# A change to a kernel

A Trainium2 kernel in raw Bass. Each change is traced through the code before it is run; then its result is given, and at the end why.

## The inputs

From the reference program:

~~~python
kernel_name = 'mk_gps_d2_gnn_r8_df8da5'
~~~

The reference program's inputs, by name, type and shape:

~~~text
x: float32 [1250, 512]
src: int32 [20000]
dst: int32 [20000]
L0_gnn_Wl0: float32 [512, 512]
L0_gnn_bl0: float32 [512]
L0_gnn_Wr0: float32 [512, 512]
L0_gnn_Wl1: float32 [512, 512]
L0_gnn_bl1: float32 [512]
L0_gnn_Wr1: float32 [512, 512]
L0_mix_w_qkv: float32 [1536, 512]
L0_mix_w_proj: float32 [512, 512]
L0_mix_b_proj: float32 [512]
L0_mix_w_q: float32 [8, 64]
L0_mix_w_k: float32 [8, 64]
L0_ffn_Wr: float32 [512, 8]
L0_ffn_br: float32 [8]
L0_ffn_W1: float32 [8, 512, 256]
L0_ffn_b1: float32 [8, 256]
L0_ffn_W2: float32 [8, 256, 512]
L0_ffn_b2: float32 [8, 512]
L1_gnn_t_emb: float32 [256]
L1_gnn_W: float32 [512, 512]
L1_gnn_b: float32 [512]
L1_gnn_Wt: float32 [256, 512]
L1_gnn_bt: float32 [512]
L1_mix_Wq: float32 [512, 512]
L1_mix_bq: float32 [512]
L1_mix_Wk: float32 [512, 512]
L1_mix_bk: float32 [512]
L1_mix_Wv: float32 [512, 512]
L1_mix_bv: float32 [512]
L1_mix_Wo: float32 [512, 512]
L1_mix_bo: float32 [512]
L1_mix_gamma: float32 [512]
L1_mix_beta: float32 [512]
L1_ffn_gate_w: float32 [64, 512]
L1_ffn_gate_b: float32 [64]
L1_ffn_w1: float32 [64, 512, 256]
L1_ffn_w3: float32 [64, 512, 256]
L1_ffn_w2: float32 [64, 256, 512]
~~~

## The kernel

This version passes the check below. Parts that the changes do not touch are left out, as marked.

~~~python
from contextlib import ExitStack
import concourse.bass as bass
from concourse import mybir
F32 = mybir.dt.float32
F16 = mybir.dt.float16
BF16 = mybir.dt.bfloat16
I32 = mybir.dt.int32
U32 = mybir.dt.uint32
ALU = mybir.AluOpType
ACT = mybir.ActivationFunctionType
AX = mybir.AxisListType
N, D, EDGES = 1250, 512, 20000
NP = 125
NT = N // NP
KD = D // 128
EC = 125
# ... lines 17 to 25 left out
CH = [(0, 500), (500, 500), (1000, 250)]
# ... lines 27 to 32 stand in the diff
E0, H0 = 8, 256
E1, H1N = 64, 256
GROUPS, GSIZE, TOPG = 8, 8, 4
CAP = 1024
ROUTE_SCALE = 2.5
BANKS = 8
SB = 128
WSETS = 4
# ... lines 41 to 46 left out
CREDIT = 2
class Products:
    def __init__(self):
        self.at, self.order, self.count = {}, [], {"act": 0, "dve": 0}
# ... lines 51 to 54 left out
    def add(self, key, consumer):
        self.count[consumer] += 1
        self.at[key] = (len(self.order), consumer, self.count[consumer])
        self.order.append(key)
        b = self.ring[self.turnof % len(self.ring)]
        self.turnof += 1
        self.banks[key], self.previous[key] = b, self.latest.get(b)
        self.latest[b] = key
    def bank(self, key):
        return self.banks[key]
    def done(self, key):
        return self.at[key][0] + 1
    def used(self, key):
        return self.at[key][1:]
# ... lines 69 to 74 left out
        self.xg, self.ahead, self.unroll, self.deep = xg, ahead, unroll, len(xg)
        self.experts, self.blocks, self.gated = experts, blocks, gated
        self.width = 2 * H1N if gated else H0
        self.parts = 6 if gated else 3
        self.wring, self.hot, self.routes, self.rank = wring, hot, routes, rank
        self.iota128, self.iota_s, self.rows, self.sums, self.b1, self.b2 = iota128, iota_s, rows, sums, b1, b2
        self.r0b, self.idxf, self.gates, self.expert_of, self.cum_i = r0b, idxf, gates, expert_of, cum_i
        self.nload, self.nblk, self.cuma, self.cumb, self.junk, self.bcols = nload, nblk, cuma, cumb, junk, bcols
        self.chosen, self.earlier = chosen, earlier
# ... lines 84 to 133 left out
def plan_products():
    pr = Products()
    def turn(ln):
        for t in range(NT):
            pr.add(("turn", ln, t), "act")
# ... lines 139 to 145 left out
    for key in (("wmix", 0), ("wmix", 1), ("top",), ("wmix", 2), ("spread",), ("wmix", 3)):
# ... lines 147 to 169 left out
    for p in range(KD):
        for c in range(NC):
# ... lines 172 to 188 stand in the diff
               wg, bg, wt, bt, wq1, wk1, bk1, wv1, bv1, wo1, bo1, gamma, beta,
               gwt, gb, w1, w3, w2, xf0_d, y0_d, xf_d, out):
    pr = plan_products()
    with ExitStack() as ctx:
        def sb(name, shape, dt=F32):
            return ctx.enter_context(nc.sbuf_tensor(name, shape, dt))
        def sem(name):
            return ctx.enter_context(nc.semaphore(name))
        X = sb("X", [128, NT, D])
        XN = sb("XN", [128, NT, D])
        XNT = sb("XNT", [128, KD, N])
        AT = sb("AT", [128, NT * N])
        T1 = sb("T1", [128, KD * N])
        T2 = sb("T2", [128, NT * D])
        H1 = sb("H1", [128, NT * D])
        WW = sb("W", [128, 4 * KD * D])
        W = [WW[:, i * KD * D:(i + 1) * KD * D] for i in range(4)]
        SM = sb("SM", [128, 3 * D])
        ident = sb("ident", [128, 128])
        head8 = sb("head8", [128, KD, HEADS])
        cols = sb("cols", [128, 40])
        st = sb("st", [NP, NT, 6])
        mv = sb("mv", [NP, NT, 2])
        nv = sb("nv", [NP, 4, NT])
        small = sb("small", [128, 152])
        psum = [ctx.enter_context(nc.psum_tensor(f"ps{i}", [128, 512], F32)) for i in range(BANKS)]
# ... lines 215 to 228 left out
        w4 = [w.rearrange("p (k d) -> p k d", k=KD) for w in W]
# ... lines 230 to 245 left out
        key = xflat[0:EC, 4420:4744]
# ... lines 247 to 282 left out
        product_done = sem("product_done")
        act_used = sem("act_used")
        dve_used = sem("dve_used")
# ... lines 286 to 295 left out
        centre_ready, head_in = sem("centre_ready"), sem("head_in")
# ... lines 297 to 300 left out
        dstep = sem("dstep")
        var_ready, std_ready, xn_ready = sem("var_ready"), sem("std_ready"), sem("xn_ready")
        L = {}
# ... lines 304 to 319 left out
        rows_out, rows0_out = sem("rows_out"), sem("rows0_out")
# ... lines 321 to 333 stand in the diff
        iota8 = sb("iota8", [NP, 8])
        def pair_of(at, width):
# ... lines 336 to 363 left out
        m0 = Moe("m0", sem, E0, BLOCKS0, False, wring=WW[:, :].rearrange("p (s f) -> p s f", s=WSETS),
# ... lines 365 to 369 left out
                 chosen=T1[0:NP, 4810:4850].bitcast(BF16), earlier=T1[0:NP, 4850:4890].bitcast(BF16),
# ... lines 371 to 374 left out
        btmp = T2[0:NP, 1536:2048]
# ... lines 376 to 382 stand in the diff
        same = W[3][:, 1024:1152]
        bob = W[3][0:NP, 1152:1664]
        gammab, betab = SM[0:NP, 512:1024], SM[0:NP, 1024:1536]
        m1 = Moe("m1", sem, E1, BLOCKS1, True, wring=AT[:, 0:WSETS * 3072].rearrange("p (s f) -> p s f", s=WSETS),
# ... lines 387 to 389 left out
                 route_now=[W[3][0:NP, 840 + 32 * i:870 + 32 * i].bitcast(BF16) for i in range(2)],
# ... lines 391 to 405 stand in the diff
            sp.dma_start(rows_i[:, 0, :], src.rearrange("(r e) -> r e", r=ER)).then_inc(edges_in, 16)
            sp.dma_start(ident[:, :], ident_d).then_inc(const_in, 16)
            sp.dma_start(rowno, iota_d[0:ER, N:N + 2]).then_inc(const_in, 16)
# ... lines 409 to 442 left out
            def expert(m, e, s):
                if m.gated:
# ... lines 445 to 448 left out
                    last, at = w2, 2048
                else:
                    sp.dma_start(m.wring[:, s, 0:1024].rearrange("p (k m) -> p k m", k=KD),
                                 w1e[e].rearrange("a (k p) m -> p (a k) m", p=128)).then_inc(m.ew_in[s], 16)
# ... lines 453 to 462 stand in the diff
                sp.wait_ge(m.table_ready, 1)
                with sp.Fori(1, m.experts // WSETS) as g:
# ... lines 465 to 484 left out
            for r0_ in range(0, N, SB):
                rn = min(SB, N - r0_)
# ... lines 487 to 494 left out
            sp.dma_start(w4[1], wview(wo1)).then_inc(L["wo"], 16)
            sp.wait_ge(product_done, pr.done(("v", NT - 1)))
            sp.dma_start(w4[2], wview(wg)).then_inc(L["wg"], 16)
            sp.dma_start(same, same_d).then_inc(L["same"], 16)
            sp.dma_start(bob, brow(bo1)).then_inc(L["bo"], 16)
# ... lines 500 to 518 stand in the diff
            nc.gpsimd.partition_all_reduce(red, cand, ER, bass.bass_isa.ReduceOp.max).then_inc(lims_red, 1)
            for m in (m0, m1):
                for j, rows in enumerate((m.rows, m.sums[0])):
                    pool.dma_start(rows[N:N + SB, :], zeros_d).then_inc(m.scattered[j], 16)
# ... lines 523 to 527 left out
            def block_loop(m, rows_there):
# ... lines 529 to 580 left out
            for t in range(NT):
# ... lines 582 to 588 stand in the diff
                               ).then_inc(merged, 16)
# ... lines 590 to 598 left out
        def take(eng, key):
            eng.wait_ge(product_done, pr.done(key))
# ... lines 601 to 609 stand in the diff
                    nc.scalar.activation(XNT[:, :, t * NP:(t + 1) * NP],
                                         p[:, 0:KD * NP].rearrange("p (k n) -> p k n", k=KD), ACT.Copy
                                         ).then_inc(act_used, 1)
            def block_loop(m):
# ... lines 614 to 617 left out
                def silu(j, n):
                    act.wait_ge(m.h_done, n)
                    if m.gated:
                        act.wait_ge(m.h_made, n - 2)
                        nc.scalar.activation(sgb[j], psum[B_H[j]][:, 0:H1N], ACT.Silu).then_inc(m.silu_done, 1)
                    else:
                        act.wait_ge(m.h_turned, n - 2)
                        nc.scalar.activation(hrb[j], psum[B_H[j]][:, 0:H0], ACT.Relu).then_inc(m.h_made, 1)
                def move_h(j, n):
                    act.wait_ge(m.h_turned, n)
                    act.wait_ge(m.y_done, n - 2)
                    nc.scalar.activation(htb[j], psum[B_TH][:, 0:H1N], ACT.Copy).then_inc(m.h_moved, 1)
# ... lines 630 to 637 stand in the diff
                        move_h(b % 2, i * u + (b + 1 + CREDIT))
                        silu((b + 1) % 2, i * u + (b + 2 + CREDIT))
# ... lines 640 to 708 left out
            act.wait_ge(stage, S_Z)
# ... lines 710 to 712 left out
            for k in range(KD):
# ... lines 714 to 725 stand in the diff
            step = [0]
            def link(ins):
                step[0] += 1
                ins.then_inc(dstep, 1)
                dve.wait_ge(dstep, step[0])
            V = nc.vector
            def mark(ins):
                step[0] += 1
                ins.then_inc(dstep, 1)
                return step[0]
            summed = [0] * NT
            def stats(rows, t):
                stat_done[0] = mark(V.bn_stats(st[:, t, :], rows[:, t, :]))
            stat_done = [0]
# ... lines 740 to 745 left out
            def newton(v, r, t):
                link(V.tensor_tensor(t, r, r, ALU.mult))
                link(V.tensor_tensor(t, t, v, ALU.mult))
                link(V.tensor_scalar(t, t, -0.5, 1.5, ALU.mult, ALU.add))
                link(V.tensor_tensor(r, r, t, ALU.mult))
# ... lines 751 to 756 left out
            def finish_norm(count):
                dve.wait_ge(dstep, stat_done[0])
                for t in range(NT):
                    last = V.bn_aggr(mv[:, t, :], st[:, t, :])
                link(last)
                rsqrt_var(count)
            def normalize(rows, to):
# ... lines 764 to 787 stand in the diff
                    V.tensor_copy(then[:, 0:1 << i], now[:, 0:1 << i])
# ... lines 789 to 795 stand in the diff
                    link(V.scalar_tensor_tensor(out=m.junk, in0=now, scalar=b, in1=m.nblk, op0=ALU.is_le,
                                                op1=ALU.mult, accum_out=done))
                    link(V.tensor_tensor(first, b, done, ALU.subtract))
                    link(V.tensor_scalar(past, ex, float(m.experts), float(64 * SB), ALU.is_ge, ALU.mult))
                    link(V.scalar_tensor_tensor(out=first, in0=first, scalar=float(SB), in1=past, op0=ALU.mult,
                                                op1=ALU.add))
# ... lines 802 to 816 stand in the diff
                for counter in (m.onehot_made, m.index_ready, m.y_scaled) + ((m.h_made,) if m.gated else ()):
                    dve.sem_inc(counter, CREDIT)
                dve.sem_inc(m.table_ready, 1)
                def one_hot(j, n, b):
# ... lines 821 to 854 left out
                def scale_y(j, n, b, landed):
# ... lines 856 to 863 left out
                    else:
                        V.tensor_tensor(ysb[j], psum[B_Y[j]][:, :], m.b2[:, bass.ds(e * D, D)], ALU.add
# ... lines 866 to 872 stand in the diff
                    indices(b % deep, b + 1 + CREDIT, slice(b, b + 1))
                make_h(0, 1 + CREDIT)
# ... lines 875 to 1120 left out
            lg, l8, li, mask0 = r0[0], r0[1], r0[2], r0[3]
# ... lines 1122 to 1131 left out
            link(V.tensor_copy(l8, li.bitcast(U32)))
            V.tensor_tensor(mask0, iota8[:, :].rearrange("p (a e) -> p a e", a=1).to_broadcast([NP, NT, E0]),
# ... lines 1134 to 1146 stand in the diff
            block_loop(m0)
# ... lines 1148 to 1217 left out
            for k in range(KD):
                for c, (c0, cn) in enumerate(CH):
# ... lines 1220 to 1222 left out
                    if j >= 4:
                        dve.wait_ge(dve_used, pr.used(("attn", (j - 4) // NC, (j - 4) % NC))[1])
                    V.tensor_scalar(b, p[:, 0:cn], 1e-6, None, ALU.max).then_inc(dve_used, 1)
                    dve.wait_ge(dve_used, pr.used(("norm", k, c))[1])
# ... lines 1227 to 1322 stand in the diff
            mm = nc.tensor.matmul
            pe_big = [None] * NG
            def bank(key):
                before = pr.before(key)
                if before:
                    who, n = pr.used(before)
                    pe.wait_ge(used_sem[who], n)
                return psum[pr.bank(key)]
            def turn(ln, between=None):
                for t in range(NT):
                    if between:
                        between(t)
                    pe.wait_ge(xn_ready, NT * ln + t + 1)
                    p = bank(("turn", ln, t))
                    for k in range(KD):
                        last = nc.tensor.transpose(p[:, k * NP:(k + 1) * NP], XN[0:NP, t, k * 128:(k + 1) * 128],
                                                   ident[0:NP, 0:NP])
                    last.then_inc(product_done, 1)
# ... lines 1341 to 1344 left out
                def add(half, t, counts, start=False, stop=False):
                    return mm(p[:, 0:cn], half[0:NP, t, k * 128:(k + 1) * 128], counts[:, t, c0:c0 + cn],
                              start=start, stop=stop, skip_group_check=True)
# ... lines 1348 to 1404 left out
            def tile_product(key, terms, width=D, inc=True):
                p = bank(key)
                n = len(terms) * KD
                i = 0
                t = key[-1]
                for a, w in terms:
                    for k in range(KD):
                        last = mm(p[0:NP, 0:width], a[:, k, t * NP:(t + 1) * NP], w[:, k, :], start=(i == 0),
                                  stop=(i == n - 1))
                        i += 1
                last.then_inc(product_done, 1)
            def cols_product(key, terms, o, c0, cn):
# ... lines 1417 to 1424 left out
                last.then_inc(product_done, 1)
            def ranks(m, key, at, width):
                p = bank(key)[0:NP, 0:width]
# ... lines 1428 to 1438 stand in the diff
                    for h, width in ((0, 128), (1, m.blocks - 128)):
# ... lines 1440 to 1445 left out
            def block_loop(m):
# ... lines 1447 to 1451 left out
                def expert(b):
                    return pe.value_load(m.expert_of[:, b], min_val=0, max_val=m.experts - 1)
# ... lines 1454 to 1495 left out
                u, deep, ahead = m.unroll, m.deep, m.ahead
# ... lines 1497 to 1504 stand in the diff
                    for first in range(0, u, 2):
                        find((first + ahead) % 2, i * u + (first + ahead + 1 + CREDIT))
# ... lines 1507 to 1531 left out
            def turn_tile(ln, t):
                pe.wait_ge(xn_ready, NT * ln + t + 1)
                p = bank(("turn", ln, t))
                for k in range(KD):
                    last = nc.tensor.transpose(p[:, k * NP:(k + 1) * NP], XN[0:NP, t, k * 128:(k + 1) * 128],
                                               ident[0:NP, 0:NP])
                last.then_inc(product_done, 1)
# ... lines 1539 to 1692 left out
            for k in range(KD):
                for c, (c0, cn) in enumerate(CH):
                    mm(bank(("norm", k, c))[:, 0:cn], ksb[:, k, :], qc[:, k, c0:c0 + cn], start=True, stop=True
                       ).then_inc(product_done, 1)
                    mm(bank(("attn", k, c))[:, 0:cn], kvb[:, k, :], qc[:, k, c0:c0 + cn], start=True, stop=True
                       ).then_inc(product_done, 1)
                    if k == c == 0:
                        pe.wait_ge(z_ready, NT)
                        pe.wait_ge(z_rest, NT)
# ... lines 1702 to 1733 stand in the diff
    import concourse.bacc as bacc
# ... lines 1735 to 1740 left out
    ident = np.eye(128, dtype=np.float32)
# ... lines 1742 to 1744 left out
    before = (np.arange(NP)[:, None] < np.arange(NP)[None, :]).astype(np.float32)
# ... lines 1746 to 1773 left out
    for name, a in named:
        arrays["in_" + name] = a
        args[name] = nc.dram_tensor("in_" + name, a.shape, mybir.dt.from_np(a.dtype), kind="ExternalInput").ap()
    args["xf0_d"] = nc.dram_tensor("layer_norm_rows_0", (N + SB, D), F32).ap()
    args["y0_d"] = nc.dram_tensor("expert_rows_0", (N + SB, D), F32).ap()
    args["xf_d"] = nc.dram_tensor("layer_norm_rows", (N + SB, D), F32).ap()
    args["out"] = nc.dram_tensor("out_0", (N + SB, D), F32, kind="ExternalOutput").ap()
# ... lines 1781 to 1783 left out
~~~

## The check

Each version is built for the chip and then run in the instruction-level simulator with its race detector on. The run must end, and the outputs must be finite and agree with the reference within bounds. A version can fail by a data race, a semaphore race, a deadlock, NaN or inf, wrong values, a read of memory that it has not written, or a refusal by the build. The simulator fills memory that was never written with NaN and refuses most reads of bytes that still belong to an earlier tile.

## Change 1, to the kernel above

~~~diff
--- before.py
+++ after.py
@@ -27,6 +27,8 @@
 NC = len(CH)
 CG = [(0, 350), (350, 350), (700, 350), (1050, 200)]
 NG = len(CG)
+TB = [(0, 6), (6, NT)]
+GATE_CH = [[(0, 500), (500, 250)], [(750, 500)]]
 HEADS, HD = 8, 64
 SCALE = HD ** -0.5
 EPS = 1e-5
@@ -172,17 +174,19 @@
             pr.add(("norm", p, c), "dve")
             pr.add(("attn", p, c), "dve")
             pr.add(("agg2", p, c), "act")
-    for t in range(NT):
-        pr.add(("out", t), "dve")
-    for t in range(NT):
-        pr.add(("gcn", t), "dve")
-    turn(3)
-    for g in range(2):
-        pr.add(("gate", g), "act")
-    for g in range(2):
-        pr.add(("pos", g), "dve")
-    pr.add(("load1",), "dve")
-    pr.add(("table1",), "dve")
+    for b, (t0, t1) in enumerate(TB):
+        for t in range(t0, t1):
+            pr.add(("out", t), "dve")
+        for t in range(t0, t1):
+            pr.add(("gcn", t), "dve")
+    for b, (t0, t1) in enumerate(TB):
+        for t in range(t0, t1):
+            pr.add(("turn", 3, t), "act")
+        for c in range(len(GATE_CH[b])):
+            pr.add(("gate", b, c), "act")
+        pr.add(("score", b), "act")
+    for key in (("pos", 0), ("load1",), ("pos", 1), ("table1",)):
+        pr.add(key, "dve")
     return pr
 def gps_kernel(nc, x, src, dst, ident_d, same_d, head_d, before_d, iota_d, win_d, cols_d, wl0t, wr0t, wl1t, bl1, wr1t,
                wq, wqt, wk, wkt, wv, wprojt, bproj, wr, br, w1e, b1e, w2e, b2e, zeros_d,
@@ -321,13 +325,14 @@
         x_ready = sem("x_ready")
         z_ready, xb_ready, xg_ready = sem("z_ready"), sem("xb_ready"), sem("xg_ready")
         gcnb_ready = sem("gcnb_ready")
+        u_ready, ug_ready, gates_in, gates_split = sem("u_ready"), sem("ug_ready"), sem("gates_in"), sem("gates_split")
         exp_ready, map_ready = sem("exp_ready"), sem("map_ready")
         soft_in, soft_out = sem("soft_in"), sem("soft_out")
         q_in, q_ready = sem("q_in"), sem("q_ready")
         mask_ready = sem("mask_ready")
         routes_filled, norm0_ready = sem("routes_filled"), sem("norm0_ready")
         stage = sem("stage")
-        S_MASK0, S_TABLE0, S_Z, S_LAST, S_TABLE1 = 1, 2, 3, 4, 5
+        S_MASK0, S_TABLE0, S_Z, S_LAST, S_TABLE1 = 1, 2, 3, 4, 6
         routerw = SM[:, 1280:1312].rearrange("p (k e) -> p k e", k=KD)
         r0 = [H1[0:NP, i * 80:(i + 1) * 80].rearrange("p (t e) -> p t e", t=NT) for i in range(6)]
         brb = H1[0:NP, 480:488]
@@ -376,7 +381,7 @@
         kr, vr, qc = xraw, h1r, t1c
         z16, aggc = x16, H1[:, 0:KD * N].rearrange("p (k n) -> p k n", k=KD)
         otc = XNT
-        yr = AT[0:NP, 0:NT * D].rearrange("p (t d) -> p t d", t=NT)
+        yr = XN[0:NP]
         staged = [W[0][:, 512 * i:512 * (i + 1)] for i in range(4)]
         kvb = W[3][:, 0:512].rearrange("p (k m) -> p k m", k=KD)
         ksb = W[3][:, 512:1024].rearrange("p (k m) -> p k m", k=KD)
@@ -391,15 +396,19 @@
                  chosen=T2[0:NP, 1920:2240].bitcast(BF16), earlier=T2[0:NP, 2240:2560].bitcast(BF16),
                  xg=xg + [XN[:, i, :] for i in range(2)], ahead=AHEAD1, unroll=UNROLL1,
                  **tables((W[1], 512), E1, BLOCKS1), **small_of(W[3], 600, 4))
-        g1 = [H1[0:NP, i * 640:(i + 1) * 640] for i in range(8)]
+        g1 = ([H1[0:NP, i * 640:(i + 1) * 640] for i in range(3)]
+              + [H1[0:NP, 1920 + 80 * i:2000 + 80 * i] for i in range(4)])
+        gate_cols = H1[0:E1, 2560:2560 + N]
         g2 = [T2[0:NP, i * 640:(i + 1) * 640] for i in range(8)]
         gwv = W[0][:, 0:256].rearrange("p (k e) -> p k e", k=KD)
-        gbb = W[1][0:NP, 0:64]
+        gbb = W[0][0:NP, 256:320]
         def group_count(eng, m):
             eng.wait_ge(m.table_ready, 1)
             blocks = eng.value_load(m.cum_i[:, m.experts - 1:m.experts], min_val=m.experts,
                                     max_val=m.blocks - m.ahead - m.unroll)
             return eng.snap((blocks + (m.unroll - 1)) // m.unroll)
+        def sel_cols(t0, t1):
+            return g2[2].rearrange("p (t e) -> p e t", t=NT)[:, :, t0:t1]
         @block.sync
         def _(sp):
             sp.dma_start(rows_i[:, 1, :], dst.rearrange("(r e) -> r e", r=ER)).then_inc(edges_in, 16)
@@ -453,10 +462,11 @@
                     last, at = w2e, 1024
                 sp.dma_start(m.wring[:, s, at:at + 1024].rearrange("p (k o) -> p k o", k=2),
                              last[e].rearrange("a (k p) m -> p (a k) m", p=128)).then_inc(m.ew_in[s], 16)
-            def experts_loop(m):
+            def experts_loop(m, begun=False):
                 loads = 48 if m.gated else 32
                 for s_ in range(WSETS):
-                    expert(m, slice(s_, s_ + 1), s_)
+                    if not begun:
+                        expert(m, slice(s_, s_ + 1), s_)
                     if s_:
                         sp.wait_ge(m.ew_in[s_ - 1], loads)
                         sp.sem_inc(m.weights_arrived, 1)
@@ -500,19 +510,26 @@
             sp.wait_ge(dve_used, pr.used(("v", NT - 1))[1])
             sp.dma_start(gammab, brow(gamma)).then_inc(L["gamma"], 16)
             sp.dma_start(betab, brow(beta)).then_inc(L["beta"], 16)
-            sp.wait_ge(product_done, pr.done(("gcn", NT - 1)))
+            sp.wait_ge(dve_used, pr.used(("attn", KD - 1, NC - 1))[1])
             sp.dma_start(gwv, wview(gwt)).then_inc(L["gw"], 16)
             sp.dma_start(gbb, brow(gb)).then_inc(L["gb"], 16)
             sp.dma_start(before_m, before_d).then_inc(L["before"], 16)
             sp.dma_start(m1.iota_s, iota_d[0:NP, 0:SB]).then_inc(L["before"], 16)
-            for t in range(NT):
-                sp.wait_ge(x_ready, t + 1)
-                sp.dma_start(out[t * NP:(t + 1) * NP, :], X[0:NP, t, :]).then_inc(rows_out, 16)
-            for t in range(NT):
-                sp.wait_ge(xn_ready, 3 * NT + t + 1)
-                sp.dma_start(xf_d[t * NP:(t + 1) * NP, :], XN[0:NP, t, :]).then_inc(rows_out, 16)
-            experts_loop(m1)
-            sp.wait_ge(rows_out, 16 * 2 * NT)
+            sp.wait_ge(product_done, pr.done(("agg2", KD - 1, NC - 1)))
+            for s_ in range(WSETS):
+                expert(m1, slice(s_, s_ + 1), s_)
+            def store_rows(to, rows, t):
+                for r0_, rn in ((0, 112), (112, NP - 112)):
+                    sp.dma_start(to[t * NP + r0_:t * NP + r0_ + rn, :], rows[r0_:r0_ + rn, t, :]).then_inc(rows_out, 16)
+            for t0, t1 in TB:
+                for t in range(t0, t1):
+                    sp.wait_ge(x_ready, t + 1)
+                    store_rows(out, X, t)
+                for t in range(t0, t1):
+                    sp.wait_ge(xn_ready, 3 * NT + t + 1)
+                    store_rows(xf_d, XN, t)
+            experts_loop(m1, True)
+            sp.wait_ge(rows_out, 16 * 4 * NT)
         @block.gpsimd
         def _(pool):
             pool.wait_ge(lims_cand, 1)
@@ -582,7 +599,21 @@
                 nc.gpsimd.tensor_tensor(X[0:NP, t, :], X[0:NP, t, :], gcnb, ALU.add).then_inc(xg_ready, 1)
             pool.wait_ge(product_done, pr.done(("agg2", KD - 1, NC - 1)))
             fill_routes(m1)
-            block_loop(m1, (rows_out, 16 * 2 * NT))
+            pool.wait_ge(L["gamma"], 16)
+            for t in range(NT):
+                pool.wait_ge(u_ready, t + 1)
+                nc.gpsimd.tensor_tensor(XN[0:NP, t, :], XN[0:NP, t, :], gammab, ALU.mult).then_inc(ug_ready, 1)
+            for b, (t0, t1) in enumerate(TB):
+                pool.wait_ge(gates_in, b + 1)
+                gate = sel_cols(t0, t1)
+                parts = [m1.routes[:, :, t0:t1, i] for i in range(3, 6)]
+                for i in range(3):
+                    nc.gpsimd.tensor_copy(parts[i], gate).then_inc(gates_split, 1)
+                    if i < 2:
+                        pool.wait_ge(gates_split, 5 * b + 2 * i + 1)
+                        nc.gpsimd.tensor_tensor(gate, gate, parts[i], ALU.subtract).then_inc(gates_split, 1)
+                        pool.wait_ge(gates_split, 5 * b + 2 * i + 2)
+            block_loop(m1, (rows_out, 16 * 4 * NT))
             pool.sem_inc(m1.pool_passed, 1)
             for a, b in ((0, 640), (640, 1200), (1200, N)):
                 pool.dma_start(out[a:b, :], xf0_d[a:b, :], accum_op=ALU.add, max_dma_last_dim=4 * D
@@ -601,9 +632,12 @@
             return psum[pr.bank(key)]
         @block.scalar
         def _(act):
-            def roots(ln):
+            def roots(ln, t0=0, t1=NT):
                 act.wait_ge(var_ready, ln + 1)
-                nc.scalar.activation(nv[:, 1, :], nv[:, 0, :], ACT.Sqrt).then_inc(std_ready, 1)
+                nc.scalar.activation(nv[:, 1, t0:t1], nv[:, 0, t0:t1], ACT.Sqrt).then_inc(std_ready, 1)
+            def centre(to, rows, t, done):
+                nc.scalar.activation(to[0:NP, t, :], rows[0:NP, t, :], ACT.Identity, bias=nv[:, 3, t:t + 1],
+                                     scale=nv[:, 2, t:t + 1]).then_inc(done, 1)
             def turned(ln):
                 for t in range(NT):
                     p = take(act, ("turn", ln, t))
@@ -630,8 +664,8 @@
                 for counter in (m.x_moved, m.h_moved, m.silu_done if m.gated else m.h_made):
                     act.sem_inc(counter, CREDIT)
                 move_x(0, 1 + CREDIT)
+                silu(0, 1 + CREDIT)
                 move_x(1, 2 + CREDIT)
-                silu(0, 1 + CREDIT)
                 u = m.unroll
                 with act.Fori(0, group_count(act, m)) as i:
                     for b in range(u):
@@ -714,12 +748,31 @@
                 for c, (c0, cn) in enumerate(CH):
                     p = take(act, ("agg2", k, c))
                     nc.scalar.activation(aggc[:, k, c0:c0 + cn], p[:, 0:cn], ACT.Copy, scale=1 / XSCALE).then_inc(act_used, 1)
-            roots(4)
-            roots(5)
-            turned(3)
-            for g in range(2):
-                p = take(act, ("gate", g))
-                nc.scalar.activation(g1[0][:, 320 * g:320 * g + 320], p[0:NP, 0:320], ACT.Sigmoid).then_inc(act_used, 1)
+            def gates(b):
+                t0, t1 = TB[b]
+                for t in range(t0, t1):
+                    p = take(act, ("turn", 3, t))
+                    nc.scalar.activation(XNT[:, :, t * NP:(t + 1) * NP],
+                                         p[:, 0:KD * NP].rearrange("p (k n) -> p k n", k=KD), ACT.Copy
+                                         ).then_inc(act_used, 1)
+                for c, (c0, cn) in enumerate(GATE_CH[b]):
+                    p = take(act, ("gate", b, c))
+                    nc.scalar.activation(gate_cols[:, c0:c0 + cn], p[0:E1, 0:cn], ACT.Sigmoid).then_inc(act_used, 1)
+                p = take(act, ("score", b))
+                nc.scalar.activation(g1[0][:, E1 * t0:E1 * t1], p[0:NP, 0:E1 * (t1 - t0)], ACT.Copy
+                                     ).then_inc(act_used, 1)
+            for b, (t0, t1) in enumerate(TB):
+                roots(4 + 2 * b, t0, t1)
+                act.wait_ge(centre_ready, 2 + 2 * b)
+                for t in range(t0, t1):
+                    centre(XN, yr, t, u_ready)
+                if b:
+                    gates(b - 1)
+                roots(5 + 2 * b, t0, t1)
+                act.wait_ge(centre_ready, 3 + 2 * b)
+                for t in range(t0, t1):
+                    centre(XN, X, t, xn_ready)
+            gates(len(TB) - 1)
             block_loop(m1)
         @block.vector
         def _(dve):
@@ -764,24 +817,24 @@
                 for t in range(NT):
                     V.tensor_scalar(to[0:NP, t, :], rows[:, t, :], mv[:, t, 0:1], nv[:, 2, t:t + 1],
                                     ALU.subtract, ALU.mult).then_inc(xn_ready, 1)
-            def sum_before(m, mask):
-                e = m.experts
+            def begin_sum(m):
                 V.tensor_copy(before16, before_m)
                 V.memset(ones16, 1.0)
-                V.memset(m.earlier[:, 0:e], 0.0)
-                link(V.tensor_copy(m.chosen, mask))
-                for t in range(1, NT):
+                link(V.memset(m.earlier[:, 0:m.experts], 0.0))
+            def add_sum(m, mask, t0, t1):
+                e = m.experts
+                link(V.tensor_copy(m.chosen[:, t0 * e:t1 * e], mask))
+                for t in range(t0 + 1, min(t1 + 1, NT)):
                     link(V.tensor_tensor(m.earlier[:, t * e:(t + 1) * e], m.earlier[:, (t - 1) * e:t * e],
                                          m.chosen[:, (t - 1) * e:t * e], ALU.add))
                 dve.sem_inc(stage, 1)
-            def block_table(m, layer, most, gate=None):
+            def block_table(m, layer, most, between=None):
                 p = take(dve, ("load" + layer,))
-                V.tensor_scalar(m.nload, p[:, 0:m.experts], float(most), None, ALU.min).then_inc(dve_used, 1)
+                V.tensor_scalar(m.nload, p[:, 0:m.experts], float(most), 1.0 / SB, ALU.min, ALU.mult
+                                ).then_inc(dve_used, 1)
                 dve.wait_ge(dve_used, pr.used(("load" + layer,))[1])
-                link(V.tensor_scalar(m.nblk, m.nload, float(SB), 1.0, ALU.is_gt, ALU.add))
-                for i in range(2, -(-most // SB)):
-                    link(V.scalar_tensor_tensor(out=m.nblk, in0=m.nload, scalar=float(SB * i), in1=m.nblk,
-                                                op0=ALU.is_gt, op1=ALU.add))
+                link(V.tensor_scalar(m.nload, m.nload, 0.5 - 0.5 / SB, 8388608.0, ALU.add, ALU.add))
+                link(V.tensor_scalar(m.nblk, m.nload, -8388608.0, 1.0, ALU.add, ALU.max))
                 link(V.tensor_copy(m.cuma, m.nblk))
                 now, then = m.cuma, m.cumb
                 for i in range((m.experts - 1).bit_length()):
@@ -789,7 +842,7 @@
                     link(V.tensor_tensor(then[:, 1 << i:], now[:, 1 << i:], now[:, 0:m.experts - (1 << i)], ALU.add))
                     now, then = then, now
                 link(V.tensor_copy(m.cum_i, now[0:1, :]))
-                for h in range(2):
+                for h in range(-(-m.blocks // 128)):
                     ex, done, first, past = (m.bcols[:, 4 * h + i:4 * h + i + 1] for i in range(4))
                     b = lane[:, h:h + 1]
                     link(V.tensor_scalar(m.junk, now, b, 0.0, ALU.is_le, ALU.add, accum_out=ex))
@@ -802,15 +855,11 @@
                     link(V.tensor_scalar(ex, ex, float(m.experts - 1), None, ALU.min))
                 dve.sem_inc(stage, 1)
                 V.tensor_copy(m.iota128, m.iota_s)
+                if between:
+                    between()
                 dve.wait_ge(routes_filled, (NT + 2) * (1 if m is m0 else 2))
-                if gate is not None:
-                    link(V.tensor_copy(m.routes[:, :, :, 3], gate))
-                    link(V.tensor_tensor(gate, gate, m.routes[:, :, :, 3], ALU.subtract))
-                    link(V.tensor_copy(m.routes[:, :, :, 4], gate))
-                    link(V.tensor_tensor(gate, gate, m.routes[:, :, :, 4], ALU.subtract))
-                    link(V.tensor_copy(m.routes[:, :, :, 5], gate))
                 p = take(dve, ("table" + layer,))
-                V.tensor_copy(m.r0b, p[0:NP, 0:m.blocks])
+                V.tensor_scalar(m.r0b, p[0:NP, 0:m.blocks], 1.0, None, ALU.add)
                 V.tensor_copy(m.expert_of, p[0:1, 256:256 + m.blocks]).then_inc(dve_used, 1)
                 dve.wait_ge(dve_used, pr.used(("table" + layer,))[1])
             def block_loop(m):
@@ -866,7 +915,9 @@
                                         ).then_inc(m.y_scaled, 1)
                 one_hot(0, 1 + CREDIT, slice(0, 1))
                 u, deep, ahead = m.unroll, m.deep, m.ahead
-                for b in range(ahead):
+                indices(0, 1 + CREDIT, slice(0, 1))
+                one_hot(1, 2 + CREDIT, slice(1, 2))
+                for b in range(1, ahead):
                     one_hot((b + 1) % 2, b + 2 + CREDIT, slice(b + 1, b + 2))
                     if b >= deep:
                         dve.wait_ge(m.gathered[b % deep], 16 * (b // deep))
@@ -1134,13 +1185,13 @@
                             l8[:, :, 0:1].to_broadcast([NP, NT, E0]), ALU.is_equal).then_inc(mask_ready, 1)
             dve.wait_ge(mask_ready, 1)
             dve.wait_ge(L["before0"], 16)
-            sum_before(m0, mask0.rearrange("p t e -> p (t e)"))
+            begin_sum(m0)
+            add_sum(m0, mask0.rearrange("p t e -> p (t e)"), 0, NT)
             p = take(dve, ("pos0",))
             V.tensor_scalar(r0[4], p[0:NP, 0:80].rearrange("p (t e) -> p t e", t=NT), 1.0, None, ALU.add
                             ).then_inc(dve_used, 1)
             dve.wait_ge(dve_used, pr.used(("pos0",))[1])
             link(V.tensor_tensor(m0.rank.rearrange("p (e t) -> p t e", t=NT), r0[4], mask0, ALU.mult))
-            V.tensor_scalar(m0.rank, m0.rank, -1.0, None, ALU.add)
             dve.wait_ge(L["iota0"], 16)
             block_table(m0, "0", N)
             dve.wait_ge(L["b2"], 16)
@@ -1227,96 +1278,136 @@
                     link(V.reciprocal(b, b))
                     p = take(dve, ("attn", k, c))
                     V.tensor_tensor(otc[:, k, c0:c0 + cn], p[:, 0:cn], b, ALU.mult).then_inc(dve_used, 1)
-            for t in range(NT):
-                p = take(dve, ("out", t))
-                dve.wait_ge(xb_ready, t + 1)
-                summed[t] = mark(V.tensor_tensor(yr[:, t, :], p[0:NP, :], XN[0:NP, t, :], ALU.add))
-                dve.wait_ge(dstep, summed[t])
-                dve.sem_inc(dve_used, 1)
-                if t:
-                    stats(yr, t - 1)
-            stats(yr, NT - 1)
-            finish_norm(5)
-            dve.wait_ge(L["gamma"], 16)
-            centred = [0] * NT
-            for t in range(NT + 2):
-                if t < NT:
-                    centred[t] = mark(V.scalar_tensor_tensor(out=yr[:, t, :], in0=yr[:, t, :], scalar=mv[:, t, 0:1],
-                                                             in1=gammab, op0=ALU.subtract, op1=ALU.mult))
+            root_no, centre_no = [4], [1]
+            def finish_part(t0, t1):
+                dve.wait_ge(dstep, stat_done[0])
+                for t in range(t0, t1):
+                    last = V.bn_aggr(mv[:, t, :], st[:, t, :])
+                link(last)
+                V.tensor_scalar(nv[:, 0, t0:t1], mv[:, t0:t1, 1], EPS, None, ALU.add).then_inc(var_ready, 1)
+                root_no[0] += 1
+                dve.wait_ge(std_ready, root_no[0])
+                link(V.reciprocal(nv[:, 2, t0:t1], nv[:, 1, t0:t1]))
+                newton(nv[:, 0, t0:t1], nv[:, 2, t0:t1], nv[:, 1, t0:t1])
+                V.scalar_tensor_tensor(out=nv[:, 3, t0:t1], in0=mv[:, t0:t1, 0], scalar=-1.0, in1=nv[:, 2, t0:t1],
+                                       op0=ALU.mult, op1=ALU.mult).then_inc(centre_ready, 1)
+            def mixed(t0, t1):
+                for t in range(t0, t1):
+                    p = take(dve, ("out", t))
+                    dve.wait_ge(xb_ready, t + 1)
+                    summed[t] = mark(V.tensor_tensor(yr[:, t, :], p[0:NP, :], XN[0:NP, t, :], ALU.add))
+                    dve.wait_ge(dstep, summed[t])
+                    dve.sem_inc(dve_used, 1)
+                    if t > t0:
+                        stats(yr, t - 1)
+                stats(yr, t1 - 1)
+                finish_part(t0, t1)
+            def passed(t0, t1):
+                for t in range(t0, t1):
                     p = take(dve, ("gcn", t))
                     dve.wait_ge(xg_ready, t + 1)
                     V.scalar_tensor_tensor(out=X[0:NP, t, :], in0=p[0:NP, :], scalar=cntc[:, t:t + 1],
                                            in1=X[0:NP, t, :], op0=ALU.mult, op1=ALU.add).then_inc(dve_used, 1)
-                if 1 <= t <= NT:
-                    u = t - 1
-                    dve.wait_ge(dstep, centred[u])
-                    dve.wait_ge(dve_used, pr.used(("gcn", u))[1])
-                    V.scalar_tensor_tensor(out=X[0:NP, u, :], in0=yr[:, u, :], scalar=nv[:, 2, u:u + 1],
-                                           in1=X[0:NP, u, :], op0=ALU.mult, op1=ALU.add).then_inc(x_ready, 1)
-                if t >= 2:
-                    dve.wait_ge(x_ready, t - 1)
-                    stats(X[0:NP], t - 2)
-            finish_norm(6)
-            normalize(X[0:NP], XN)
+            def joined(t0, t1):
+                for t in range(t0, t1):
+                    dve.wait_ge(ug_ready, t + 1)
+                    dve.wait_ge(dve_used, pr.used(("gcn", t))[1])
+                    V.tensor_tensor(X[0:NP, t, :], X[0:NP, t, :], XN[0:NP, t, :], ALU.add).then_inc(x_ready, 1)
+                    if t > t0:
+                        dve.wait_ge(x_ready, t)
+                        stats(X[0:NP], t - 1)
+                dve.wait_ge(x_ready, t1)
+                stats(X[0:NP], t1 - 1)
+                finish_part(t0, t1)
+            score, s, top2, gs_, g8_, gi_, gm_ = g1
+            mask_, kept_, sel_ = g2[0], g2[1], g2[2]
             def by_tile(v, e=E1):
-                return v[:, 0:NT * e].rearrange("p (t e) -> p t e", t=NT)
-            score, s, top2, gs, g8, gi, gm, pen = (v for v in g1)
-            dve.wait_ge(L["gw"], 16)
-            dve.wait_ge(L["gb"], 16)
-            dve.wait_ge(act_used, pr.used(("gate", 1))[1])
-            link(V.tensor_tensor(by_tile(s), by_tile(score),
-                                 gbb.rearrange("p (a e) -> p a e", a=1).to_broadcast([NP, NT, E1]), ALU.add))
-            for i in range(NT * GROUPS):
-                last = V.max(top2[:, 8 * i:8 * i + 8], s[:, 8 * i:8 * i + 8])
-            link(last)
-            t3 = top2.rearrange("p (i j) -> p i j", j=8)
-            link(V.tensor_tensor(gs[:, 0:80].rearrange("p (i j) -> p i j", j=1), t3[:, :, 0:1], t3[:, :, 1:2], ALU.add))
-            for t in range(NT):
-                last = V.max(g8[:, 8 * t:8 * t + 8], gs[:, 8 * t:8 * t + 8])
-            link(last)
-            for t in range(NT):
-                last = V.max_index(gi[:, 8 * t:8 * t + 8].bitcast(U32), g8[:, 8 * t:8 * t + 8], gs[:, 8 * t:8 * t + 8])
-            link(last)
-            link(V.tensor_copy(g8[:, 0:80], gi[:, 0:80].bitcast(U32)))
-            i8 = iota8[:, :].rearrange("p (a e) -> p a e", a=1).to_broadcast([NP, NT, 8])
-            gmv, gsv, g8v = by_tile(gm, 8), by_tile(gs, 8), by_tile(g8, 8)
-            link(V.tensor_tensor(gmv, i8, g8v[:, :, 0:1].to_broadcast([NP, NT, 8]), ALU.is_equal))
-            for j in range(1, TOPG):
-                link(V.tensor_tensor(gsv, i8, g8v[:, :, j:j + 1].to_broadcast([NP, NT, 8]), ALU.is_equal))
-                link(V.tensor_tensor(gmv, gmv, gsv, ALU.add))
-            link(V.tensor_scalar(gm[:, 0:80], gm[:, 0:80], 1e30, -1e30, ALU.mult, ALU.add))
-            s3 = s.rearrange("p (i j) -> p i j", j=8)
-            link(V.tensor_tensor(s3, s3, gm[:, 0:80].rearrange("p (i j) -> p i j", j=1).to_broadcast([NP, 80, 8]),
-                                 ALU.add))
-            for t in range(NT):
-                last = V.max(g8[:, 8 * t:8 * t + 8], s[:, E1 * t:E1 * t + E1])
-            link(last)
-            rep, mask, sel = g2[0], g2[1], g2[2]
-            for t in range(NT):
-                last = V.match_replace(rep[:, E1 * t:E1 * t + E1], g8[:, 8 * t:8 * t + 8], s[:, E1 * t:E1 * t + E1],
-                                       -3e38)
-            link(last)
-            V.tensor_scalar(mask, rep, -2e38, None, ALU.is_le).then_inc(mask_ready, 1)
-            dve.wait_ge(mask_ready, 2)
-            dve.wait_ge(L["before"], 32)
-            sum_before(m1, mask)
-            link(V.tensor_tensor(sel, score, mask, ALU.mult))
-            link(V.tensor_reduce(gs[:, 0:NT], by_tile(sel), AX.X, ALU.add))
-            link(V.reciprocal(gs[:, 0:NT], gs[:, 0:NT]))
-            link(V.tensor_scalar(gs[:, 0:NT], gs[:, 0:NT], ROUTE_SCALE, None, ALU.mult))
-            link(V.tensor_tensor(by_tile(sel), by_tile(sel),
-                                 gs[:, 0:NT].rearrange("p (t a) -> p t a", a=1).to_broadcast([NP, NT, E1]), ALU.mult))
-            for g in range(2):
-                p = take(dve, ("pos", g))
-                V.tensor_scalar(pen[:, 320 * g:320 * g + 320], p[0:NP, 0:320], 1.0, None, ALU.add)
-                V.tensor_scalar(rep[:, 320 * g:320 * g + 320], p[0:NP, 0:320], float(CAP), None, ALU.is_lt
-                                ).then_inc(dve_used, 1)
+                return v.rearrange("p (t e) -> p t e", e=e)
+            def choose(b):
+                t0, t1 = TB[b]
+                n = t1 - t0
+                wide, narrow = slice(E1 * t0, E1 * t1), slice(8 * t0, 8 * t1)
+                gs, g8, gi, gm = (v[:, narrow] for v in (gs_, g8_, gi_, gm_))
+                sc, rep = s[:, wide], sel_[:, wide]
+                if b == 0:
+                    dve.wait_ge(L["gb"], 16)
+                dve.wait_ge(act_used, pr.used(("score", b))[1])
+                link(V.tensor_tensor(by_tile(sc), by_tile(score[:, wide]),
+                                     gbb.rearrange("p (a e) -> p a e", a=1).to_broadcast([NP, n, E1]), ALU.add))
+                for i in range(n * GROUPS):
+                    at = E1 * t0 + 8 * i
+                    last = V.max(top2[:, at:at + 8], s[:, at:at + 8])
+                link(last)
+                t3 = top2[:, wide].rearrange("p (i j) -> p i j", j=8)
+                link(V.tensor_tensor(gs.rearrange("p (i j) -> p i j", j=1), t3[:, :, 0:1], t3[:, :, 1:2], ALU.add))
+                for t in range(n):
+                    last = V.max(g8[:, 8 * t:8 * t + 8], gs[:, 8 * t:8 * t + 8])
+                link(last)
+                for t in range(n):
+                    last = V.max_index(gi[:, 8 * t:8 * t + 8].bitcast(U32), g8[:, 8 * t:8 * t + 8],
+                                       gs[:, 8 * t:8 * t + 8])
+                link(last)
+                link(V.tensor_copy(g8, gi.bitcast(U32)))
+                i8 = iota8[:, :].rearrange("p (a e) -> p a e", a=1).to_broadcast([NP, n, 8])
+                gmv, gsv, g8v = by_tile(gm, 8), by_tile(gs, 8), by_tile(g8, 8)
+                link(V.tensor_tensor(gmv, i8, g8v[:, :, 0:1].to_broadcast([NP, n, 8]), ALU.is_equal))
+                for j in range(1, TOPG):
+                    link(V.tensor_tensor(gsv, i8, g8v[:, :, j:j + 1].to_broadcast([NP, n, 8]), ALU.is_equal))
+                    link(V.tensor_tensor(gmv, gmv, gsv, ALU.add))
+                link(V.tensor_scalar(gm, gm, 1e30, -1e30, ALU.mult, ALU.add))
+                s3 = sc.rearrange("p (i j) -> p i j", j=8)
+                link(V.tensor_tensor(s3, s3, gm.rearrange("p (i j) -> p i j", j=1).to_broadcast([NP, 8 * n, 8]),
+                                     ALU.add))
+                for t in range(t0, t1):
+                    last = V.max(g8_[:, 8 * t:8 * t + 8], s[:, E1 * t:E1 * t + E1])
+                link(last)
+                for t in range(t0, t1):
+                    last = V.match_replace(sel_[:, E1 * t:E1 * t + E1], g8_[:, 8 * t:8 * t + 8],
+                                           s[:, E1 * t:E1 * t + E1], -3e38)
+                link(last)
+                V.tensor_scalar(mask_[:, wide], rep, -2e38, None, ALU.is_le).then_inc(mask_ready, 1)
+                dve.wait_ge(mask_ready, 2 + b)
+                if b == 0:
+                    dve.wait_ge(L["before"], 32)
+                    begin_sum(m1)
+                add_sum(m1, mask_[:, wide], t0, t1)
+            def weigh(b):
+                t0, t1 = TB[b]
+                n = t1 - t0
+                wide = slice(E1 * t0, E1 * t1)
+                gs = gs_[:, t0:t1]
+                link(V.tensor_tensor(sel_[:, wide], score[:, wide], mask_[:, wide], ALU.mult))
+                link(V.tensor_reduce(gs, by_tile(sel_[:, wide]), AX.X, ALU.add))
+                link(V.reciprocal(gs, gs))
+                link(V.tensor_scalar(gs, gs, ROUTE_SCALE, None, ALU.mult))
+                link(V.tensor_tensor(by_tile(sel_[:, wide]), by_tile(sel_[:, wide]),
+                                     gs.rearrange("p (t a) -> p t a", a=1).to_broadcast([NP, n, E1]), ALU.mult))
+            def keep(b):
+                t0, t1 = TB[b]
+                wide = slice(E1 * t0, E1 * t1)
+                p = take(dve, ("pos", b))[0:NP, 0:E1 * (t1 - t0)]
+                link(V.scalar_tensor_tensor(out=kept_[:, wide], in0=p, scalar=float(CAP), in1=mask_[:, wide],
+                                            op0=ALU.is_lt, op1=ALU.mult))
+                V.tensor_tensor(sel_[:, wide], sel_[:, wide], kept_[:, wide], ALU.mult).then_inc(gates_in, 1)
+                V.scalar_tensor_tensor(out=m1.rank.rearrange("p (e t) -> p t e", t=NT)[:, t0:t1, :], in0=by_tile(p),
+                                       scalar=1.0, in1=by_tile(kept_[:, wide]), op0=ALU.add, op1=ALU.mult
+                                       ).then_inc(dve_used, 1)
+            mixed(*TB[0])
+            passed(*TB[0])
+            joined(*TB[0])
+            mixed(*TB[1])
+            passed(*TB[1])
+            joined(*TB[1])
+            choose(0)
+            weigh(0)
+            keep(0)
+            choose(1)
+            def last_part():
+                weigh(1)
+                keep(1)
+            block_table(m1, "1", CAP, last_part)
             dve.wait_ge(dve_used, pr.used(("pos", 1))[1])
-            link(V.tensor_tensor(sel, sel, rep, ALU.mult))
-            link(V.tensor_tensor(rep, rep, mask, ALU.mult))
-            link(V.tensor_tensor(m1.rank.rearrange("p (e t) -> p t e", t=NT), by_tile(pen), by_tile(rep), ALU.mult))
-            link(V.tensor_scalar(m1.rank, m1.rank, -1.0, None, ALU.add))
-            block_table(m1, "1", CAP, by_tile(sel).rearrange("p t e -> p e t"))
+            dve.wait_ge(gates_split, 5 * len(TB))
             block_loop(m1)
         @block.tensor
         def _(pe):
@@ -1428,11 +1519,13 @@
                 mm(p, before16, m.chosen[:, at:at + width], start=True, stop=False)
                 mm(p, ones16.to_broadcast([NP, NP]), m.earlier[:, at:at + width], start=False, stop=True
                    ).then_inc(product_done, 1)
-            def load_and_table(m, layer):
+            def load_and_table(m, layer, between=None):
                 p = bank(("load" + layer,))[:, 0:m.experts]
                 mm(p, ones16.to_broadcast([NP, 128]), m.chosen[:, (NT - 1) * m.experts:], start=True, stop=False)
                 mm(p, ones16.to_broadcast([NP, 128]), m.earlier[:, (NT - 1) * m.experts:], start=False, stop=True
                    ).then_inc(product_done, 1)
+                if between:
+                    between()
                 pe.wait_ge(stage, S_TABLE0 if m is m0 else S_TABLE1)
                 p = bank(("table" + layer,))
                 for at, i in ((0, 2), (256, 0)):
@@ -1497,8 +1590,8 @@
                 for b in range(ahead):
                     find(b % 2, b + 1 + CREDIT)
                 turn_x(0, 1 + CREDIT, 0, 16)
+                hidden(0, 1 + CREDIT, expert(slice(0, 1)))
                 turn_x(1, 2 + CREDIT, 1, 16)
-                hidden(0, 1 + CREDIT, expert(slice(0, 1)))
                 odd = pe.alloc_register(f"odd{m.experts}")
                 pe.reg_mov(odd, expert(slice(1, 2)))
                 with pe.Fori(0, group_count(pe, m)) as i:
@@ -1702,32 +1795,39 @@
                     gather_piece("agg2", z16, k, c)
             pe.wait_ge(dve_used, pr.used(("attn", KD - 1, NC - 1))[1])
             pe.wait_ge(L["wo"], 16)
-            for t in range(NT):
-                tile_product(("out", t), [(otc, w4[1])])
             pe.wait_ge(act_used, pr.used(("agg2", KD - 1, NC - 1))[1])
             pe.wait_ge(L["wg"], 16)
-            for t in range(NT):
-                tile_product(("gcn", t), [(aggc, w4[2])])
-            def gate(t):
-                g, j = divmod(t, 5)
-                if t == 0:
-                    pe.wait_ge(L["gw"], 16)
-                if j == 0:
-                    bank(("gate", g))
-                p = psum[pr.bank(("gate", g))]
-                pe.wait_ge(act_used, pr.used(("turn", 3, t))[1])
-                for k in range(KD):
-                    last = mm(p[0:NP, j * E1:(j + 1) * E1], XNT[:, k, t * NP:(t + 1) * NP], gwv[:, k, :],
-                              start=(k == 0), stop=(k == KD - 1))
-                if j == 4:
+            for t0, t1 in TB:
+                for t in range(t0, t1):
+                    tile_product(("out", t), [(otc, w4[1])])
+                for t in range(t0, t1):
+                    tile_product(("gcn", t), [(aggc, w4[2])])
+            def gate(b):
+                t0, t1 = TB[b]
+                for t in range(t0, t1):
+                    turn_tile(3, t)
+                pe.wait_ge(L["gw"], 16)
+                for c, (c0, cn) in enumerate(GATE_CH[b]):
+                    p = bank(("gate", b, c))
+                    pe.wait_ge(act_used, pr.used(("turn", 3, min(t1, -(-(c0 + cn) // NP)) - 1))[1])
+                    for k in range(KD):
+                        last = mm(p[0:E1, 0:cn], gwv[:, k, :], XNT[:, k, c0:c0 + cn], start=(k == 0),
+                                  stop=(k == KD - 1))
                     last.then_inc(product_done, 1)
-            turn(3, lambda t: gate(t - 4) if 4 <= t < 8 else None)
-            for t in range(4, NT):
-                gate(t)
+                p = bank(("score", b))
+                pe.wait_ge(act_used, pr.used(("gate", b, len(GATE_CH[b]) - 1))[1])
+                for t in range(t0, t1):
+                    last = nc.tensor.transpose(p[0:NP, E1 * (t - t0):E1 * (t - t0 + 1)],
+                                               gate_cols[:, t * NP:(t + 1) * NP], ident[0:E1, 0:E1])
+                last.then_inc(product_done, 1)
+            gate(0)
+            gate(1)
+            t0, t1 = TB[0]
             pe.wait_ge(stage, S_LAST)
-            for g in range(2):
-                ranks(m1, ("pos", g), 320 * g, 320)
-            load_and_table(m1, "1")
+            ranks(m1, ("pos", 0), E1 * t0, E1 * (t1 - t0))
+            pe.wait_ge(stage, S_LAST + 1)
+            t0, t1 = TB[1]
+            load_and_table(m1, "1", lambda: ranks(m1, ("pos", 1), E1 * t0, E1 * (t1 - t0)))
             block_loop(m1)
 def kernel(x, src, dst, **w):
     import numpy as np
~~~

### Trace

1. The diff in order.
- Constants `TB`, `GATE_CH`. Product plan split in two parts, with keys `("gate", b, c)`, `("score", b)` and tail order pos0, load1, pos1, table1.
- New semaphores; `S_TABLE1` becomes 6.
- `yr` moves from AT to XN; `g1` is repacked, `gate_cols` added, `gbb` moves to W[0], `sel_cols` added.
- SP: gate and table constants load earlier, m1 experts load earlier, row stores are split.
- Pool: multiplies XN by gamma and splits the gates.
- ACT: partial `roots`, `centre`, `gates`; prologue `silu(0)` moves up.
- DVE: `begin_sum`/`add_sum`, block counts by rounding, shift of `rank` and `r0b`, prologue order, and the whole layer tail.
- PE: `between`, prologue order, new tail.

2. Do the product plan and the engines agree? Plan: out0-5, gcn0-5, out6-9, gcn6-9, turn 0-5, gate(0,0), gate(0,1), score0, turn 6-9, gate(1,0), score1, pos0, load1, pos1, table1. PE issues out and gcn per `TB`, then `gate(0)`, `gate(1)`, `ranks` for pos0, load, `between()` for pos1, table. `last.then_inc(product_done, 1)` sits inside the chunk loop, so each gate chunk counts once. DVE takes pos0 in `keep(0)`, load1 at the top of `block_table`, pos1 in `last_part`, then table1. ACT takes turns, chunks, score per part. All orders match.

3. Is `stage` right? m0 gives 1 and 2, `S_Z` is 3. `begin_sum` does not increment; `add_sum` gives 4 and 5, and the table 6. PE waits 4, then `S_LAST + 1` = 5, then 6. Closed.

4. Prefix sums: part 0 computes `earlier` for t=1..6, where tile 6 is `earlier[5]+chosen[5]`. Part 1 computes t=7..9. Pos0 reads columns 0:384 of both arrays; part 1 writes `chosen` 384:640 and `earlier` 448:640. No overlap with PE's read, and load1 reads tile 9 after stage 5.

5. Root handshake: `finish_part` runs four times, giving `var_ready` 5,6,7,8 and `centre_ready` 2,3,4,5 if it stood at 1; `centre_no=[1]` and ACT's first wait of 2 agree with that, though the earlier increments are left out. ACT waits var 5, centre 2, var 6, centre 3, var 7, centre 4, var 8, centre 5. Could part 0's second `reciprocal` overwrite `nv[:,2,0:6]` while ACT centres u? `joined` has waited `ug_ready` 6, which Pool raises after `u_ready` 6, so those reads are over. Part 1 uses columns 6:10.

6. XN in place. `mixed` reads XN[t] after `xb_ready` and writes the sum there. Its `stats` precede `centre_ready`; ACT writes in place and raises `u_ready`; Pool waits that and L["gamma"], multiplies, raises `ug_ready`; DVE waits and adds into X. ACT's next write of XN[t] follows `centre_ready` 3 or 5, after the joins. SP reads XN after `xn_ready` 31..40. X is added to only after the gcn wait, and SP reads it after `x_ready`. The chain is closed on every link. Bias and scale are per-partition [125,1] operands, which the Trainium skill's ScalarE page allows.

7. Is there a deadlock? ACT does part 1's u centring before `gates(0)`, so DVE `joined(1)` can advance. PE reaches gate(0) after gcn9; its bank waits need DVE `passed(1)`, which precedes `joined(1)`. `roots(7)` then follows `gates(0)`, which needs only PE and banks used by then. SP waits only for agg2 and loaded constants before its stores. No cycle.

8. Gates. Chunk (0,500) waits turn 3, (500,250) waits turn 5, (750,500) waits turn min(10,10)-1=9. Output is 64 partitions by at most 500 fp32, within one bank. Score transposes 64x125 into 125x64, six of them filling 384 columns, after the last sigmoid's `act_used`. `gate_cols` is H1 2560:3810 and `g1` ends at 2240: disjoint. H1's `aggc` is dead, since turn products follow all gcn products. XNT as `otc` is dead likewise.

9. Block count: load k gives k/128 + 0.49609375 + 2^23. k=0: rounds to 0, max gives 1. k=1: 0.5039 gives 1. k=128: 1.496 gives 1. k=129: 1.5039 gives 2. k=1250: 10.26 gives 10, the ceiling of 9.77. VectorE computes in fp32, so the rounding happens. Equal to the old count.

10. `rank` loses its -1 and `r0b` gains 1. If `one_hot` takes their difference, both shifts cancel; absent tokens give 0 minus at least 1, negative as before. The body of `one_hot` is left out, and both operands reach it changed by the same constant.

11. Pool split: waits 5b+1 .. 5b+4 against increments 1..5 for b=0 and 6..10 for b=1; each read of `gate` or a part waits its producer. DVE waits 10 before the loop. Does DVE `choose(1)` clash with Pool on `sel_`? Pool holds columns 0:384 and DVE writes 384:640. `parts` has [125, e, t] order, as does `sel_cols`. GpSimd touches only SBUF here.

12. Stores: 2 DMAs × 2 targets × 10 tiles × 16 = 640 = `16 * 4 * NT`. The gathers into XN tiles 0,1 follow that wait. Rows 0:112 and 112:125 cover the tile.

13. Early loads: the experts fill AT 0:12288 after agg2, AT's last printed reader, and `yr` no longer lives there. `gbb` at W[0] 256:320 borders `gwv` 0:256. The places of `before_m` and `m1.iota_s` are left out; if either lay in W[1] or W[2], it would meet PE's reads in out or gcn. `gbb` did lie in W[1] and was moved away. Nothing printed shows an overlap.

14. Prologue: PE does turn_x 0, hidden 0, turn_x 1; ACT move_x 0, silu 0, move_x 1. These mirror each other. DVE `indices(0)` needs only find 0, which needs one-hot 0. One-hot counts then run 1, 2, 3 and on, with none skipped. `experts_loop(m1, True)` keeps the `ew_in` waits of 48.

15. The `bcols` loop now has ceil(blocks/128) trips, agreeing with PE widths 128 and blocks-128.

16. Weighing: no fault appears in the printed lines. The riskiest new access is `yr` in XN, shared by several engines; `ug_ready` and `centre_ready` close it. The left-out placement of early-loaded constants remains the main doubt. The forecast is a pass.

Verdict before the run: it passes the check (chance of passing: 73 in 100).

### Result

The version passed the check. It also gave the right result on a Trainium2 chip.

## Why change 1 passed

A near version failed with a semaphore race:

~~~text
SemaphoreRace: The program ends on core 0 but no engine of the core is ordered after these semaphore increments. Wait for each on core 0 before the program ends (a plain Pool drain also waits for Pool's own DMAs):
  semaphore $171 in_gamma: SP (I-258) (incremented it to 16)
~~~

From that version to this one:

~~~diff
--- before.py
+++ after.py
@@ -186,8 +186,6 @@
             pr.add(("gate", b, c), "act")
         pr.add(("score", b), "act")
-    pr.add(("pos", 0), "dve")
-    pr.add(("pos", 1), "dve")
-    pr.add(("load1",), "dve")
-    pr.add(("table1",), "dve")
+    for key in (("pos", 0), ("load1",), ("pos", 1), ("table1",)):
+        pr.add(key, "dve")
     return pr
 def gps_kernel(nc, x, src, dst, ident_d, same_d, head_d, before_d, iota_d, win_d, cols_d, wl0t, wr0t, wl1t, bl1, wr1t,
@@ -602,4 +600,5 @@
             pool.wait_ge(product_done, pr.done(("agg2", KD - 1, NC - 1)))
             fill_routes(m1)
+            pool.wait_ge(L["gamma"], 16)
             for t in range(NT):
                 pool.wait_ge(u_ready, t + 1)
@@ -1404,7 +1403,8 @@
             keep(0)
             choose(1)
-            weigh(1)
-            keep(1)
-            block_table(m1, "1", CAP)
+            def last_part():
+                weigh(1)
+                keep(1)
+            block_table(m1, "1", CAP, last_part)
             dve.wait_ge(dve_used, pr.used(("pos", 1))[1])
             dve.wait_ge(gates_split, 5 * len(TB))
@@ -1520,9 +1520,11 @@
                 mm(p, ones16.to_broadcast([NP, NP]), m.earlier[:, at:at + width], start=False, stop=True
                    ).then_inc(product_done, 1)
-            def load_and_table(m, layer):
+            def load_and_table(m, layer, between=None):
                 p = bank(("load" + layer,))[:, 0:m.experts]
                 mm(p, ones16.to_broadcast([NP, 128]), m.chosen[:, (NT - 1) * m.experts:], start=True, stop=False)
                 mm(p, ones16.to_broadcast([NP, 128]), m.earlier[:, (NT - 1) * m.experts:], start=False, stop=True
                    ).then_inc(product_done, 1)
+                if between:
+                    between()
                 pe.wait_ge(stage, S_TABLE0 if m is m0 else S_TABLE1)
                 p = bank(("table" + layer,))
@@ -1821,8 +1823,10 @@
             gate(0)
             gate(1)
-            for b, (t0, t1) in enumerate(TB):
-                pe.wait_ge(stage, S_LAST + b)
-                ranks(m1, ("pos", b), E1 * t0, E1 * (t1 - t0))
-            load_and_table(m1, "1")
+            t0, t1 = TB[0]
+            pe.wait_ge(stage, S_LAST)
+            ranks(m1, ("pos", 0), E1 * t0, E1 * (t1 - t0))
+            pe.wait_ge(stage, S_LAST + 1)
+            t0, t1 = TB[1]
+            load_and_table(m1, "1", lambda: ranks(m1, ("pos", 1), E1 * t0, E1 * (t1 - t0)))
             block_loop(m1)
 def kernel(x, src, dst, **w):
~~~

The easiest place to break was the handover of `gammab`. The change deletes the vector block that held `dve.wait_ge(L["gamma"], 16)`. The multiply by `gammab` goes to Pool. SP still issues `sp.dma_start(gammab, brow(gamma)).then_inc(L["gamma"], 16)`. The new `pool.wait_ge(L["gamma"], 16)` before Pool's first multiply closes it. By the Trainium skill's DMA page, the data has landed only at the full 16.

The near version lacks that line. Its message says no engine is ordered after `in_gamma` reached 16 at SP (I-258). The deciding rule comes from the message: some engine of the core must be ordered after each DMA's semaphore increment before the program ends. In the near version Pool's read of `gammab` was also not ordered by this semaphore; the message does not name it. The original kernel was protected by the deleted vector wait.

The other new links also hold in the printed code. `yr` in `XN` passes through `centre_ready`, `u_ready` and `ug_ready`. The gate splits end in `dve.wait_ge(gates_split, 5 * len(TB))`, which is 10.

The trace in hindsight. The forecast was right. Step 6 decided it: it names Pool's wait on `L["gamma"]` before the multiply. Step 1 never lists the deleted vector wait, and step 16 credits `ug_ready` and `centre_ready` rather than this line.

Step 7 is false in "SP waits only for agg2 and loaded constants before its stores". SP also waits for `dve_used` at v and at the last attn, and every store waits for `x_ready` or `xn_ready`. No cycle follows.

Steps 10 (`one_hot`), 12 (gathers), 13 (constant placement, readers of `AT`), 14 (`indices`) and 15 (block counts) rest on left-out lines. The pass settles the doubt of step 13 for the simulator, and the correct chip result fits it.

To carry over. When a rewrite moves the consumer of a DMA-loaded constant to another engine, find the deleted wait on that load's semaphore and check that the new consumer waits for the full 16 before its first read.
